# A change to a kernel

A Trainium2 kernel in raw Bass. Each change is traced through the code before it is run; then its result is given, and at the end why.

## The inputs

From the reference program:

~~~python
kernel_name = 'mk_macaron_d1_jaxref_r8_55cd96'
~~~

The reference program's inputs, by name, type and shape:

~~~text
L0_attn_x: float32 [8, 512, 128]
L0_attn_w_qkv: float32 [3072, 128]
L0_attn_w_fproj: float32 [64, 32]
L0_attn_b_fproj: float32 [64]
L0_attn_w_out: float32 [128, 1024]
L0_attn_b_out: float32 [128]
L0_ffn_gate_w: float32 [8, 128]
L0_ffn_we_gate: float32 [8, 128, 128]
L0_ffn_we_up: float32 [8, 128, 128]
L0_ffn_we_down: float32 [8, 128, 128]
L0_ffn_ws_gate: float32 [256, 128]
L0_ffn_ws_up: float32 [256, 128]
L0_ffn_ws_down: float32 [128, 256]
~~~

## The kernel

This version passes the check below. Parts that the changes do not touch are left out, as marked.

~~~python
from contextlib import ExitStack
import concourse.bass as bass
from concourse import mybir
F32 = mybir.dt.float32
F32R = mybir.dt.float32r
BF16 = mybir.dt.bfloat16
I32 = mybir.dt.int32
ALU = mybir.AluOpType
ACT = mybir.ActivationFunctionType
AX = mybir.AxisListType
P = 128
B, T, D = 8, 512, 128
TT = T // P
HEADS, DH = 16, 64
INNER = HEADS * DH
PAIRS = HEADS // 2
NF = 32
E, NSH, TOPK = 8, 2, 2
GROUPS = NSH + E
CAPACITY = -(-5 * B * T * TOPK // (4 * E))
# ... lines 21 to 23 left out
PARTS = 4
# ... lines 25 to 33 left out
class Steps:
    def __init__(self, eng, sem, base=0):
        self.eng, self.sem, self.base, self.n = eng, sem, base, 0
    def mark(self, ins):
        ins.then_inc(self.sem, 1)
        self.n += 1
    def wait(self):
        self.eng.wait_ge(self.sem, self.base + self.n)
    def link(self, ins):
        self.mark(ins)
        self.wait()
def macaron(nc, x, w_gate_up, w_down, gate_t, w_qk, w_v, w_out, b_out, fproj, bproj,
            rope, fourier, consts, consts_b, sel, out):
    with ExitStack() as ctx:
# ... lines 48 to 51 left out
        x_tok = sb("x_tok", [P, B, TT, D])
# ... lines 53 to 56 left out
        gate_w = sb("gate_w", [P, E])
        gate_hi = sb("gate_hi", [P, E], F32R)
        gate_lo = sb("gate_lo", [P, E], F32R)
        qk_hi = sb("qk_hi", [P, PAIRS, PARTS, P], F32R)
        qk_lo = sb("qk_lo", [P, PAIRS, PARTS, P], F32R)
# ... lines 62 to 64 left out
        bo = sb("bo", [P, 1])
        rope_t = sb("rope_t", [P, 2, T])
        fenc = sb("fenc", [P, 2, T])
        ident = sb("ident", [P, P])
        ident_b = sb("ident_b", [P, P], BF16)
        before_b = sb("before_b", [P, P], BF16)
        ones_b = sb("ones_b", [P, P], BF16)
        lower = sb("lower", [P, E, E])
        sel_b = sb("sel_b", [P, E, P], BF16)
        x_hi = sb("x_hi", [P, T], F32R)
        x_lo = sb("x_lo", [P, T], F32R)
# ... lines 76 to 87 left out
        st_qk = work[:, 0:PAIRS * PARTS * P].rearrange("p (a b n) -> p a b n", a=PAIRS, b=PARTS)
# ... lines 89 to 107 left out
        rope_tmp = sb("rope_tmp", [P, PARTS, T])
# ... lines 109 to 115 left out
        fourier_s, fproj_s = work[0:NF, free:free + T], work[0:NF, free + T:free + T + P]
        bproj_s = sb("bproj_s", [P, 1])
        bank = [ctx.enter_context(nc.psum_tensor(f"bank{i}", [P, T], F32)) for i in range(8)]
        in_x, in_ffn, in_att, in_small = sem("in_x"), sem("in_ffn"), sem("in_att"), sem("in_small")
        in_first, in_fourier, in_x0 = sem("in_first"), sem("in_fourier"), sem("in_x0")
        consts_ready = sem("consts_ready")
        w_hi_ready, w_lo_ready = sem("w_hi_ready"), sem("w_lo_ready")
        fenc_ps, fenc_ready = sem("fenc_ps"), sem("fenc_ready")
        dve_step = {ph: sem(f"dve_step_{ph}") for ph in ("setup", "f1", "att", "f2")}
        stored = sem("stored")
        q_split = sem("q_split")
        k_own_low = sem("k_own_low")
        k_far_high = sem("k_far_high")
        block = ctx.enter_context(nc.Block())
# ... lines 130 to 154 stand in the diff
            act.wait_ge(fenc_ps, 1)
            nc.scalar.activation(fenc[:, 1, :], bank[6][:], ACT.Identity, bias=bproj_s[:, 0:1]).then_inc(fenc_ready, 1)
            act.wait_ge(fenc_ready, 1)
            nc.scalar.activation(fenc[:, 0, :], fenc[:, 1, :], ACT.Copy, scale=QSCALE).then_inc(fenc_ready, 1)
        def ffn_weights_high(act):
            act.wait_ge(in_ffn, 32)
            nc.scalar.activation(gu_hi[:].rearrange("p g n -> p (g n)"), st_gu, ACT.Copy).then_inc(w_hi_ready, 1)
            nc.scalar.activation(down_hi[:].rearrange("p g n -> p (g n)"), st_down, ACT.Copy).then_inc(w_hi_ready, 1)
        def setup_dve(dve):
            nc.vector.memset(ones_b[:], 1.0).then_inc(consts_ready, 1)
            nc.vector.memset(comb_t[:], 0.0).then_inc(consts_ready, 1)
        def gate_low(dve):
            dve.wait_ge(w_hi_ready, 1)
            nc.vector.tensor_tensor(gate_lo[:], gate_w[:], gate_hi[:], ALU.subtract).then_inc(w_lo_ready, 1)
        def gate_up_low(dve):
            dve.wait_ge(w_hi_ready, 2)
            nc.vector.tensor_tensor(gu_lo[:].rearrange("p g n -> p (g n)"), st_gu,
                                    gu_hi[:].rearrange("p g n -> p (g n)"), ALU.subtract).then_inc(w_lo_ready, 1)
        def down_low(dve):
            dve.wait_ge(w_hi_ready, 3)
            nc.vector.tensor_tensor(down_lo[:].rearrange("p g n -> p (g n)"), st_down,
                                    down_hi[:].rearrange("p g n -> p (g n)"), ALU.subtract).then_inc(w_lo_ready, 1)
        def setup_pe(pe):
            pe.wait_ge(in_fourier, 48)
            nc.tensor.matmul(bank[6][:], fproj_s, fourier_s, start=True, stop=True).then_inc(fenc_ps, 1)
        def norm_stage(steps, n, xb):
            even, odd = stats[:, :, 0:3], stats[:, :, 3:6]
            steps.wait()
            if n == 0:
                for t in range(TT):
                    steps.mark(nc.vector.bn_stats(stats[:, t, :], xb(t)))
            elif n == 1:
                steps.mark(nc.vector.tensor_tensor(mv[:, :, 0], even[:, :, 1], odd[:, :, 1], ALU.add))
                steps.mark(nc.vector.tensor_tensor(mv[:, :, 1], even[:, :, 1], odd[:, :, 1], ALU.subtract))
                steps.mark(nc.vector.tensor_tensor(ve[:], even[:, :, 2], odd[:, :, 2], ALU.add))
            elif n == 2:
                steps.mark(nc.vector.tensor_scalar(mean[:], mv[:, :, 0], 0.5, None, ALU.mult))
                steps.mark(nc.vector.tensor_scalar(rs[:], ve[:], 1.0 / D, EPS, ALU.mult, ALU.add))
                steps.mark(nc.vector.tensor_tensor(nt[:, 0, :], mv[:, :, 1], mv[:, :, 1], ALU.mult))
            elif n == 3:
                steps.mark(nc.vector.scalar_tensor_tensor(ve[:], nt[:, 0, :], 0.25, rs[:], ALU.mult, ALU.add))
            elif n == 4:
                steps.mark(nc.vector.tensor_scalar(rsi[:], ve[:].bitcast(I32), 1, None, ALU.logical_shift_right))
            elif n == 5:
                steps.mark(nc.vector.tensor_scalar(rs[:].bitcast(I32), rsi[:], -1, RSQRT_MAGIC, ALU.mult, ALU.add))
            elif n < LN_STAGES - 1:
                if n % 3 == 0:
                    steps.mark(nc.vector.tensor_tensor(nt[:, 0, :], ve[:], rs[:], ALU.mult))
                    steps.mark(nc.vector.tensor_scalar(nt[:, 2, :], rs[:], -0.5, None, ALU.mult))
                elif n % 3 == 1:
                    steps.mark(nc.vector.tensor_tensor(nt[:, 1, :], nt[:, 0, :], rs[:], ALU.mult))
                else:
                    steps.mark(nc.vector.scalar_tensor_tensor(rs[:], nt[:, 1, :], -3.0, nt[:, 2, :],
                                                              ALU.add, ALU.mult))
            else:
                for t in range(TT):
                    last = nc.vector.tensor_scalar(xn[:, t, :], xb(t), mean[:, t:t + 1], rs[:, t:t + 1],
                                                   ALU.subtract, ALU.mult)
                    if t < TT - 1:
                        steps.mark(last)
                return last
        def layer_norm(steps, xb):
            for n in range(LN_STAGES):
                last = norm_stage(steps, n, xb)
            return last
        def ffn(tag, last, follow=None):
            s = {n: sem(f"{tag}_{n}") for n in (
                "xn_ready", "xt_ps", "x_hi_ready", "x_lo_ready", "logits_t", "logits_copied", "logits",
                "shifted", "exps", "masks", "pos", "comb_parts", "comb_ps", "comb_ready", "gu_ps", "silu",
                "gated", "weight_ps", "hidden", "hid_hi_ready", "hid_lo_ready", "y_ps", "y_copied",
                "yt_ps", "x_done")}
            G, U, C = (bank[0], bank[1]), (bank[2], bank[3]), (bank[4], bank[5])
            Y, M = bank[6], bank[7]
            YT = C[1]
            M_log = M[:, 0:TT * E]
            M_comb = M[0:SPLIT3 * E, 0:T // 2].bitcast(BF16)
            step_sem, route_sem = dve_step[tag], sem(f"{tag}_route_step")
            x2_hi, x2_lo = q_st[:, 0], q_st[:, 1]
            hid = work[:, 4096 + INNER:4096 + INNER + NH * T].rearrange("p (n t) -> p n t", n=NH)
            y_f, log_t = rope_tmp[:, 0, :], rope_tmp[:, 1, :]
            LAG_Y = 4
# ... lines 236 to 241 stand in the diff
            def groups(eng, step, end):
                for k in range(OPEN):
                    step(0, k, False, True)
                with eng.Fori(0, B - 1) as b:
                    for k in range(OPEN, GROUPS):
                        step(b, k, True, True)
                    for k in range(OPEN):
                        step(b + 1, k, True, True)
                for k in range(OPEN, GROUPS):
                    step(B - 1, k, True, False)
                end(B)
            def group(b, k):
# ... lines 254 to 258 left out
            def pe(pe):
                def front(b):
                    pe.wait_ge(s["xn_ready"], b + 1)
                    for t in range(TT):
                        ins = nc.tensor.transpose(M[:, t * P:(t + 1) * P], xn[:, t, :], ident[:])
                    ins.then_inc(s["xt_ps"], 1)
                def gate(b):
                    pe.wait_ge(s["x_hi_ready"], b + 1)
                    pe.wait_ge(s["x_lo_ready"], b + 1)
                    for n, (w, a) in enumerate(((gate_hi, x2_hi), (gate_hi, x2_lo), (gate_lo, x2_hi))):
                        ins = nc.tensor.matmul(M[0:E, :], w[:], of_batch(a, b), start=(n == 0), stop=(n == 2))
                    ins.then_inc(s["logits_t"], 1)
                def turn_logits(b):
                    pe.wait_ge(s["logits_copied"], b + 1)
                    for t in range(TT):
                        ins = nc.tensor.transpose(M[:, t * P:(t + 1) * P], log_t[:, t * P:(t + 1) * P], ident[:])
                    ins.then_inc(s["logits"], 1)
                def gate_up(b, k, before, more):
                    if k == 0:
                        pe.wait_ge(s["x_lo_ready"], b + 1)
                    for dst, j, read in ((G[k % 2], 0, "silu"), (U[k % 2], GROUPS, "gated")):
# ... lines 280 to 283 left out
                        for n, (w, a) in enumerate(((gu_hi, x2_hi), (gu_lo, x2_hi), (gu_hi, x2_lo))):
# ... lines 285 to 287 left out
                def positions(b):
                    pe.wait_ge(s["masks"], b + 1)
                    nc.tensor.matmul(M_log, before_b[:], mask_b[:].rearrange("p t e -> p (t e)"),
# ... lines 291 to 298 left out
                def combine_t(b):
                    pe.wait_ge(s["comb_parts"], b + 1)
                    for t in range(TT):
                        ins = nc.tensor.transpose(M_comb[:, t * P:(t + 1) * P],
                                                  comb3[:, t, :, :].rearrange("p a e -> p (a e)"), ident_b[:])
                    ins.then_inc(s["comb_ps"], 1)
                def weights(b, k):
# ... lines 306 to 312 left out
                    nc.tensor.matmul(C[k % 2][:], sel_b[:, e, :], comb_t[:],
                                     start=True, stop=True).then_inc(s["weight_ps"], 1)
                def project(b, k, before):
# ... lines 316 to 318 left out
                    for n, (w, a) in enumerate(((down_hi, hid_hi), (down_lo, hid_hi), (down_hi, hid_lo))):
                        ins = nc.tensor.matmul(Y[:], w[:, k, :], a[:, k % 2, :], start=(k == 0 and n == 0),
                                               stop=(k == GROUPS - 1 and n == 2))
                    ins.then_inc(s["y_ps"], 1)
                def transpose_y(b):
                    pe.wait_ge(s["y_copied"], b)
                    pe.wait_ge(s["hidden"], b * E)
                    for t in range(TT):
                        ins = nc.tensor.transpose(YT[:, t * P:(t + 1) * P], y_f[:, t * P:(t + 1) * P], ident[:])
                    ins.then_inc(s["yt_ps"], 1)
                def between(b, k, before, more):
                    if k == GATE_AT and more:
                        gate(b + 1)
                    if k < 2 and before:
                        weights(b - 1, GROUPS + k - 2)
                    if k - 2 >= NSH:
                        weights(b, k - 2)
                    if k == POSITIONS_AT:
                        positions(b)
                    if before or k >= LAG_Y:
                        project(*behind(b, k, LAG_Y), before)
                def step(b, k, before, more):
                    gate_up(b, k, before, more)
                    if k == COMBINE_AT:
                        combine_t(b)
                    if k == 3 and before:
                        transpose_y(b)
                    if follow and not more:
                        follow["tensor"](pe, k)
                    if more:
                        if k == FRONT_AT:
                            front(b + 1)
                        if k == LOGITS_AT:
                            turn_logits(b + 1)
                def end(b):
                    weights(b - 1, GROUPS - 2)
                    weights(b - 1, GROUPS - 1)
                    for k in range(LAG_Y):
                        project(*behind(b, k, LAG_Y), True)
                    transpose_y(b)
                if tag == "f1":
                    pe.wait_ge(in_first, 32)
                    front(0)
# ... lines 362 to 368 stand in the diff
                else:
                    pe.wait_ge(att["x_done"], B)
                    front(0)
                    gate(0)
                    turn_logits(0)
                groups(pe, step, end)
            def act(act):
                def x_high(b):
                    act.wait_ge(s["xt_ps"], b + 1)
                    nc.scalar.activation(of_batch(x2_hi, b), M[:], ACT.Copy).then_inc(s["x_hi_ready"], 1)
                def copy_logits(b):
                    act.wait_ge(s["logits_t"], b + 1)
                    nc.scalar.activation(log_t, M[:], ACT.Copy).then_inc(s["logits_copied"], 1)
# ... lines 382 to 398 left out
                def copy_y(b):
                    act.wait_ge(s["y_ps"], b * GROUPS)
                    nc.scalar.activation(y_f, Y[:], ACT.Copy, scale=0.5).then_inc(s["y_copied"], 1)
# ... lines 402 to 423 left out
                if tag == "f1":
# ... lines 425 to 427 left out
                if tag == "f2":
                    act.wait_ge(q_split, B * PAIRS)
                    act.wait_ge(k_own_low, B * PAIRS)
                    act.wait_ge(k_far_high, B * PAIRS)
                groups(act, step, end)
            def dve(dve):
# ... lines 434 to 437 left out
                def x_low(b):
                    dve.wait_ge(s["x_hi_ready"], b + 1)
                    nc.vector.tensor_tensor(of_batch(x2_lo, b), M[:], of_batch(x2_hi, b),
                                            ALU.subtract).then_inc(s["x_lo_ready"], 1)
                def route_stage(n, b):
# ... lines 443 to 454 left out
                    elif n == 4:
                        routed.mark(tt(big(2), big(1), per_e(small_t(2)), ALU.mult))
# ... lines 457 to 461 left out
                    elif n == 6:
                        routed.mark(tt(pair_ge[:], pair_ge[:], lower[:].unsqueeze(1).broadcast_to([P, TT, E, E]),
                                      ALU.mult))
# ... lines 465 to 470 left out
                    elif n == 10:
                        dve.wait_ge(s["masks"], b + 1)
                        routed.mark(tt(big(4), big(2), mask_b[:], ALU.mult))
# ... lines 474 to 481 left out
                    elif n == 14:
                        routed.mark(tt(big(5), big(4), per_e(small_t(5)), ALU.mult))
                    elif n == 15:
                        dve.wait_ge(s["pos"], b + 1)
                        routed.mark(nc.vector.scalar_tensor_tensor(big(6), before_it, float(CAPACITY), big(5),
                                                                  ALU.is_lt, ALU.mult))
# ... lines 488 to 502 left out
                def gated(b, k, before):
# ... lines 504 to 512 left out
                    nc.vector.tensor_tensor(dst, act_g[:, k % 2, :], U[k % 2][:],
                                            ALU.mult).then_inc(s["gated"], 1)
                def weighted(b, k):
# ... lines 516 to 519 left out
                    nc.vector.tensor_tensor(hid[:, k % NH, :], prod[:, k % 2, :], C[k % 2][:],
                                            ALU.mult).then_inc(s["hidden"], 1)
                def residual(b):
                    dve.wait_ge(s["yt_ps"], b)
                    xb = x_tok[:, bass.ds(b - 1, 1), :, :].rearrange("p a t d -> p (a t d)")
                    nc.vector.tensor_tensor(xb, YT[:], xb, ALU.add).then_inc(s["x_done"], 1)
                    dve.wait_ge(s["x_done"], b)
                def norm_and_route(norms, b_norm, routes, b_route):
                    for n in range(max(len(norms), len(routes))):
                        if n < len(routes):
                            route_stage(routes[n], b_route)
                        if n < len(norms):
                            ins = norm_stage(steps, norms[n], x_tile(b_norm & (B - 1)))
                            if ins is not None:
                                ins.then_inc(s["xn_ready"], 1)
                def step(b, k, before, more):
                    if k == 3 and before:
                        residual(b)
                    gated(b, k, before)
                    if k == 0 and before:
# ... lines 540 to 555 stand in the diff
                        follow["low"](dve, b)
                    if follow and not more:
                        follow["vector"](dve, k)
                def end(b):
                    weighted(b - 1, GROUPS - 1)
                    residual(b)
                steps, routed = Steps(dve, step_sem), Steps(dve, route_sem)
                routed.mark(nc.vector.memset(count[:], 0.0))
                routed.mark(nc.vector.memset(count_b[:], 0.0))
                if tag == "f1":
                    dve.wait_ge(in_x0, 16)
                    layer_norm(steps, lambda t: x_tok[:, 0, t, :]).then_inc(s["xn_ready"], 1)
                    gate_low(dve)
                    x_low(0)
# ... lines 570 to 578 stand in the diff
                    route_stage(0, 0)
                    route_stage(1, 0)
                for k in (7, 8, 9):
                    norm_and_route((), 1, ROUTE_EARLY_AT[k], 0)
                for k in range(OPEN):
                    step(0, k, False, True)
                first, first_routed = steps.n, routed.n
                with dve.Fori(0, B - 1) as b:
                    steps = Steps(dve, step_sem, b * LN_STEPS + first)
                    routed = Steps(dve, route_sem, b * ROUTE_STEPS + first_routed)
                    for k in range(OPEN, GROUPS):
                        step(b, k, True, True)
# ... lines 591 to 593 left out
                for k in range(OPEN, GROUPS):
                    step(B - 1, k, True, False)
                end(B)
            def pool(pool):
# ... lines 598 to 605 left out
                with pool.Fori(0, B - 1) as b:
# ... lines 607 to 610 left out
                for k in range(2, GROUPS):
                    hidden_low(B - 1, k, True)
            def sync(sp):
                if last:
                    with sp.Fori(0, B) as b:
                        sp.wait_ge(s["x_done"], b + 1)
                        sp.dma_start(out[bass.ds(b, 1)].rearrange("a (t p) d -> p (a t) d", p=P),
                                     x_tok[:, bass.ds(b, 1)].rearrange("p a t d -> p (a t) d")).then_inc(stored, 16)
                    sp.wait_ge(stored, 16 * B)
            early_steps = []
            def early_norm(dve, n):
                if n == 0:
                    early_steps.append(Steps(dve, step_sem))
# ... lines 624 to 630 stand in the diff
                "v_ps", "v_ready", "scores", "maxes", "probs", "pt_ps", "pt_ready", "o_ps",
                "rec_ready", "rec_t_ps", "rec_t_ready", "rec_ps", "rec_copied", "o_ready",
                "y_ps", "y_copied", "yt_ps", "x_done")}
            S, PT = (bank[0], bank[1]), (bank[2], bank[3])
            O, R, J, Y = bank[4], bank[5], bank[6], bank[7]
            R_t = R[0:SPLIT3 * UNITS, 0:P // 2].bitcast(BF16)
            y_end = prob[:, 0, :]
            rec_t = comb_t[:, 0:P]
            step_sem, pool_step = dve_step["att"], sem("pool_step")
            ORDER = (2, 3, 0, 1)
            OWN = (slice(0, DH), slice(DH, P))
            FAR = (slice(DH, P), slice(0, DH))
            PARTS_AT = {0: (0,), 1: (1,), 2: (2, 3)}
            PART_BANK = (J, R, J, R)
            V_BANK = (Y, O, PT[0], PT[1])
# ... lines 646 to 652 stand in the diff
            REC_STEPS = 5
# ... lines 654 to 670 stand in the diff
                                     scale=QSCALE).then_inc(w_hi_ready, 1)
            def qk_low(dve, b):
                dve.wait_ge(w_hi_ready, b + 4)
                pair = bass.ds(b, 1)
                nc.vector.tensor_tensor(qk_lo[:, pair, 2:4], st_qk[:, pair, 2:4], qk_hi[:, pair, 2:4], ALU.subtract)
                nc.vector.scalar_tensor_tensor(qk_lo[:, pair, 0:2], st_qk[:, pair, 0:2], QSCALE,
                                               qk_hi[:, pair, 0:2], ALU.mult, ALU.subtract).then_inc(w_lo_ready, 1)
            def early_act(act, k):
                if k in (FILL_AT + 1, FILL_AT + 2):
                    cols = slice((k - FILL_AT - 1) * T, (k - FILL_AT) * T)
                    nc.scalar.activation(v_hi[:, cols], st_v[:, cols], ACT.Copy).then_inc(w_hi_ready, 1)
                if k == EARLY_FRONT:
# ... lines 683 to 694 stand in the diff
                    nc.vector.tensor_tensor(v_lo[:, cols], st_v[:, cols], v_hi[:, cols],
                                            ALU.subtract).then_inc(w_lo_ready, 1)
# ... lines 697 to 702 stand in the diff
                with eng.Fori(0, B - 1) as b:
                    for j in range(OPEN, PAIRS):
                        pair(b, j, 2, True)
                    for j in range(OPEN):
                        pair(b + 1, j, 2, True)
                for j in range(OPEN, PAIRS):
                    pair(B - 1, j, 2, False)
                end(B - 1)
            def unit_of(b, j, u):
# ... lines 712 to 718 stand in the diff
                def roped(b, j, i):
                    pe.wait_ge(s["roped"], b * (PAIRS * PARTS) + (j * PARTS + i + 1))
                def project(b, j, i):
                    if i >= 2:
                        roped(b, j, i - 2)
                    for n, (w, a) in enumerate(((qk_hi, x_hi), (qk_lo, x_hi), (qk_hi, x_lo))):
                        ins = nc.tensor.matmul(PART_BANK[i][:], w[:, j % PAIRS, ORDER[i], :], a[:],
                                               start=(n == 0), stop=(n == 2))
                    ins.then_inc(s["qk_ps"], 1)
                def values(b, half, t, to=J):
                    if t and to is J:
                        pe.wait_ge(s["v_ready"], b * (2 * TT) + (half * TT + t))
                    cols = slice(half * T, (half + 1) * T)
                    tok = slice(t * P, (t + 1) * P)
                    for n, (a, w) in enumerate(((x_hi, v_hi), (x_lo, v_hi), (x_hi, v_lo))):
                        ins = nc.tensor.matmul(to[:], a[:, tok], w[:, cols], start=(n == 0), stop=(n == 2))
                    ins.then_inc(s["v_ps"], 1)
                def scores(b, j, u, first):
# ... lines 737 to 743 left out
                    for i, k in enumerate((k_hh, k_ll)):
# ... lines 745 to 747 left out
                def transposes(b, j, u, first=False):
# ... lines 749 to 751 left out
                    for k in range(TT):
                        ins = nc.tensor.transpose(PT[u % 2][:, k * P:(k + 1) * P],
                                                  prob[:, u % NP, k * P:(k + 1) * P], ident[:])
# ... lines 755 to 766 left out
                def transpose_reciprocals(b, j):
                    pe.wait_ge(s["rec_ready"], b * PAIRS + (j + 1))
                    nc.tensor.transpose(R_t, rec3[:, j % 2].rearrange("p a h t -> p (a h t)"), ident_b[:])\
                      .then_inc(s["rec_t_ps"], 1)
                def reciprocals(b, j):
                    pe.wait_ge(s["rec_t_ready"], b * PAIRS + (j + 1))
                    for qt in range(TT):
                        for h in range(2):
                            ins = nc.tensor.matmul(R[h * DH:(h + 1) * DH, qt * P:(qt + 1) * P],
                                                   sel_b[:, h * TT + qt, 0:DH], rec_t, start=True, stop=True)
                    ins.then_inc(s["rec_ps"], 1)
                def project_out(b, j):
                    pe.wait_ge(s["o_ready"], b * PAIRS + (j + 1))
                    j = j % PAIRS
                    nc.tensor.matmul(Y[:], wo[:, j, :], o_t[:, j % 2, :], start=(j == 0),
                                     stop=(j == PAIRS - 1)).then_inc(s["y_ps"], 1)
                def transpose_y(b, y):
                    pe.wait_ge(s["y_copied"], b)
                    for t in range(TT):
                        ins = nc.tensor.transpose(Y[:, t * P:(t + 1) * P], y[:, t * P:(t + 1) * P], ident[:])
                    ins.then_inc(s["yt_ps"], 1)
                def pair(b, j, before, more):
                    nxt = more or j < PAIRS - 1
                    batch_before = not (isinstance(b, int) and b == 0)
                    for u in range(UNITS):
                        scores(b, j, u, before == 0)
                        if nxt:
                            if u == 0 and j == PAIRS - 1:
                                pe.wait_ge(s["x_lo_ready"], b + 2)
# ... lines 796 to 799 left out
                            for i in PARTS_AT.get(u, ()):
                                project(b, j + 1, i)
                        if (j, u) == (FRONT_PAIR, FRONT_UNIT) and more:
                            roped(b, j + 1, 2)
                            front(b + 1)
                        if j in V_PAIR and u in V_AT and (more or j != PAIRS - 1):
                            if u == V_AT[0]:
                                roped(b, j + 1, 2)
# ... lines 808 to 814 left out
                        if before and u == 5:
                            if nxt:
                                roped(b, j + 1, 3)
                            transpose_reciprocals(b, j - 1)
                        if before == 2 and u == 6:
                            if j == 2 and batch_before:
                                pe.wait_ge(s["x_done"], b)
# ... lines 822 to 825 left out
                            transpose_y(b, y_t)
                def end(b):
                    j = PAIRS - 1
                    for u in range(UNITS - LAG, UNITS):
                        transposes(b, j, u)
                    pe.wait_ge(s["rec_copied"], b * PAIRS + j)
                    transpose_reciprocals(b, j)
                    project_out(b, j - 1)
                    for k in range(TT):
                        apply_v(b, j, k)
                    reciprocals(b, j)
                    project_out(b, j)
# ... lines 838 to 848 stand in the diff
            def act(act):
                def x_high(b):
                    act.wait_ge(s["xt_ps"], b + 1)
                    nc.scalar.activation(x_hi[:], J[:], ACT.Copy).then_inc(s["x_hi_ready"], 1)
                def values(b, half, t, of=J):
                    act.wait_ge(s["v_ps"], b * (2 * TT) + (half * TT + t + 1))
                    nc.scalar.activation(v_all[:, t, half * T:(half + 1) * T], of[:], ACT.Copy)\
                      .then_inc(s["v_ready"], 1)
                def exponentials(b, j, u, first):
                    act.wait_ge(s["maxes"], unit_of(b, j, u + 1))
                    if not first or u >= NP:
                        act.wait_ge(s["pt_ps"], unit_of(b, j, u + 1 - NP))
# ... lines 861 to 869 left out
                def far_high(b, j):
                    act.wait_ge(s["added"], b * (2 * PAIRS) + (2 * j + 1))
                    for h in range(2):
                        ins = nc.scalar.activation(k_hh[FAR[h], j % 2, h, :], rope_tmp[OWN[h], 2, :], ACT.Copy)
# ... lines 874 to 877 left out
                def spread_reciprocals(b, j, before):
# ... lines 879 to 881 left out
                    nc.scalar.activation(rec_all[:], R[:], ACT.Copy).then_inc(s["rec_copied"], 1)
                def copy_y(b, to):
                    act.wait_ge(s["y_ps"], b * PAIRS)
                    nc.scalar.activation(to, Y[:], ACT.Identity, bias=bo[:, 0:1]).then_inc(s["y_copied"], 1)
# ... lines 886 to 913 left out
                act.wait_ge(w_lo_ready, W_ALL)
# ... lines 915 to 918 left out
            def dve(dve):
                def x_low(b):
                    dve.wait_ge(s["x_hi_ready"], b + 1)
                    nc.vector.tensor_tensor(x_lo[:], J[:], x_hi[:], ALU.subtract).then_inc(s["x_lo_ready"], 1)
                def rope_part(b, j, i):
                    dve.wait_ge(s["qk_ps"], b * (PAIRS * PARTS) + (j * PARTS + i + 1))
                    nc.vector.tensor_tensor(rope_tmp[:, ORDER[i], :], PART_BANK[i][:], rope_t[:, ORDER[i] % 2, :],
                                            ALU.mult).then_inc(s["roped"], 1)
                def k_own_high(b, j):
                    dve.wait_ge(s["added"], b * (2 * PAIRS) + (2 * j + 1))
                    for h in range(2):
                        ins = nc.vector.tensor_copy(k_hh[OWN[h], j % 2, h, :], rope_tmp[OWN[h], 2, :])
                    ins.then_inc(s["own_high"], 1)
                def k_far_low(b, j):
                    dve.wait_ge(s["own_high"], b * PAIRS + (j + 1))
                    for h in range(2):
                        steps.mark(nc.vector.tensor_tensor(k_ll[FAR[h], j % 2, h, :], rope_tmp[OWN[h], 2, :],
                                                           k_hh[OWN[h], j % 2, h, :], ALU.subtract))
                def q_high(b, j):
                    dve.wait_ge(s["added"], b * (2 * PAIRS) + (2 * j + 2))
                    for h in range(2):
                        steps.mark(nc.vector.tensor_copy(q_st[OWN[h], j % 2, h, :], rope_tmp[OWN[h], 0, :]))
                def q_low(b, j):
                    steps.wait()
                    for h in range(2):
                        ins = nc.vector.tensor_tensor(q_st[FAR[h], j % 2, h, :], rope_tmp[OWN[h], 0, :],
# ... lines 945 to 965 left out
                def normalise(b, j):
                    dve.wait_ge(s["o_ps"], b * PAIRS + (j + 1))
                    dve.wait_ge(s["rec_copied"], b * PAIRS + (j + 1))
                    nc.vector.tensor_tensor(o_t[:, j % 2, :], O[:], rec_all[:], ALU.mult).then_inc(s["o_ready"], 1)
                def residual(b):
                    dve.wait_ge(s["yt_ps"], b)
                    which = slice(b - 1, b) if isinstance(b, int) else bass.ds(b - 1, 1)
                    xb = x_tok[:, which, :, :].rearrange("p a t d -> p (a t d)")
                    nc.vector.tensor_tensor(xb, Y[:], xb, ALU.add).then_inc(s["x_done"], 1)
                    dve.wait_ge(s["x_done"], b)
                def pair(b, j, before, more):
                    nxt = more or j < PAIRS - 1
                    batch_before = not (isinstance(b, int) and b == 0)
                    for u in range(UNITS):
# ... lines 980 to 982 left out
                        if nxt:
                            for i in PARTS_AT.get(u, ()):
                                rope_part(b, j + 1, i)
                            {3: k_own_high, 4: k_far_low, 5: q_high, 6: q_low}.get(u, nothing)(b, j + 1)
# ... lines 987 to 994 left out
                        if more and (j, u) in NORM_AT:
                            ins = norm_stage(steps, NORM_AT.index((j, u)), x_tile(b + 1))
                            if ins is not None:
                                ins.then_inc(s["xn_ready"], 1)
                        if not more and (j, u) in NORM_AT:
                            ffn2["early_norm"](dve, NORM_AT.index((j, u)))
                def end(b):
                    j = PAIRS - 1
                    normalise(b, j - 1)
                    for n in range(REC_STEPS):
                        reciprocals(b, j, n)
# ... lines 1006 to 1014 stand in the diff
                q_high(0, 0)
                q_low(0, 0)
                for j in range(OPEN):
                    pair(0, j, min(j, 2), True)
                first = steps.n
                per = LN_STEPS + (REC_STEPS - 1 + 4) * PAIRS
                with dve.Fori(0, B - 1) as b:
                    steps = Steps(dve, step_sem, b * per + first)
                    for j in range(OPEN, PAIRS):
                        pair(b, j, 2, True)
                    for j in range(OPEN):
                        pair(b + 1, j, 2, True)
                    assert steps.n == per, (steps.n, per)
                steps = Steps(dve, step_sem, (B - 1) * per + first)
                for j in range(OPEN, PAIRS):
                    pair(B - 1, j, 2, False)
                end(B - 1)
            def pool(pool):
                def rotate(g, parity):
                    tmp = lambda part: rope_tmp[:, part, :]
                    steps = Steps(pool, pool_step, g * 3)
                    pool.wait_ge(s["roped"], g * PARTS + 2)
                    steps.link(nc.gpsimd.tensor_tensor(tmp(3), tmp(3), fenc[:, 1, :], ALU.add))
                    nc.gpsimd.tensor_tensor(tmp(2), tmp(2), tmp(3), ALU.add).then_inc(s["added"], 1)
                    pool.wait_ge(s["roped"], g * PARTS + PARTS)
# ... lines 1040 to 1049 left out
                with pool.Fori(0, B * PAIRS // 2) as two:
                    rotate(two * 2, 0)
                    rotate(two * 2 + 1, 1)
            return dict(tensor=pe, scalar=act, vector=dve, gpsimd=pool, x_done=s["x_done"],
                        early=dict(tensor=early_pe, scalar=early_act, vector=early_dve, fill_at=FILL_AT,
                                   high=qk_high, low=qk_low))
        def x_tile(b):
            return lambda t: x_tok[:, bass.ds(b, 1), t, :].rearrange("p a d -> p (a d)")
        att = attention()
        ffn1, ffn2 = ffn("f1", False, follow=att["early"]), ffn("f2", True)
        @block.sync
        def _(sp):
            setup_sync(sp)
            ffn2["sync"](sp)
        @block.scalar
        def _(act):
            setup_act(act)
            ffn1["scalar"](act)
# ... lines 1068 to 1070 left out
        def _(dve):
            setup_dve(dve)
            ffn1["vector"](dve)
# ... lines 1074 to 1076 left out
        def _(pe):
            setup_pe(pe)
            ffn1["tensor"](pe)
# ... lines 1080 to 1082 left out
        def _(pool):
            ffn1["gpsimd"](pool)
            att["gpsimd"](pool)
            ffn2["gpsimd"](pool)
def kernel(L0_attn_x, L0_attn_w_qkv, L0_attn_w_fproj, L0_attn_b_fproj, L0_attn_w_out, L0_attn_b_out,
# ... lines 1088 to 1098 left out
    qk = qk.reshape(PARTS, PAIRS, P, D).transpose(3, 1, 0, 2)
# ... lines 1100 to 1103 left out
    fproj = a(L0_attn_w_fproj).T
# ... lines 1105 to 1109 left out
    rope = np.stack([cos, sin]).astype(np.float32)
    rope = np.concatenate([rope, rope], axis=1).transpose(1, 0, 2)
    nf = np.arange(1, NF // 2 + 1, dtype=np.float32)
    fa = (nf[:, None] * pos[None, :]).astype(np.float64)
    fourier = np.concatenate([np.sin(fa), np.cos(fa)]).astype(np.float32)
    ident = np.eye(P, dtype=np.float32)
    lower = np.zeros((P, P), np.float32)
    lower[:, :E * E] = (np.arange(E)[None, :] < np.arange(E)[:, None]).reshape(-1)
    before = np.triu(np.ones((P, P), np.float32), 1)
    sel = np.zeros((P, E, P), np.float32)
    for r in range(SPLIT3 * E):
        sel[r, r % E] = 1.0
    bf = ml_dtypes.bfloat16
    arrays = {
# ... lines 1124 to 1126 left out
        "gate_t": a(L0_ffn_gate_w).T,
# ... lines 1128 to 1130 left out
        "b_out": a(L0_attn_b_out)[:, None],
        "fproj": np.concatenate([fproj, fproj], axis=1),
        "bproj": np.concatenate([a(L0_attn_b_fproj)] * 2)[:, None],
        "rope": rope.reshape(P, -1),
        "fourier": fourier,
        "consts": np.stack([ident, lower]),
        "consts_b": np.stack([before, ident]).astype(bf),
        "sel": sel.reshape(P, -1).astype(bf),
# ... lines 1139 to 1141 left out
    for name, v in arrays.items():
        v = np.ascontiguousarray(v)
        inputs[f"in_{name}"] = v
        args.append(nc.dram_tensor(f"in_{name}", v.shape, mybir.dt.from_np(v.dtype), kind="ExternalInput").ap())
    out = nc.dram_tensor("out", (B, T, D), F32, kind="ExternalOutput").ap()
# ... lines 1147 to 1149 left out
~~~

## The check

Each version is built for the chip and then run in the instruction-level simulator with its race detector on. The run must end, and the outputs must be finite and agree with the reference within bounds. A version can fail by a data race, a semaphore race, a deadlock, NaN or inf, wrong values, a read of memory that it has not written, or a refusal by the build. The simulator fills memory that was never written with NaN and refuses most reads of bytes that still belong to an earlier tile.

## Change 1, to the kernel above

~~~diff
--- before.py
+++ after.py
@@ -130,25 +130,25 @@
         progs = {e: [] for e in ("sync", "scalar", "vector", "tensor", "gpsimd")}
         def setup_sync(sp):
             sp.dma_start(x_tok[:, 0], x[0].rearrange("(t p) d -> p t d", p=P)).then_inc(in_x0, 16)
+            sp.dma_start(ident[:], consts[0]).then_inc(in_first, 16)
+            sp.dma_start(gate_w[:], gate_t).then_inc(in_first, 16)
             sp.dma_start(st_gu, w_gate_up).then_inc(in_ffn, 16)
+            sp.dma_start(fourier_s, fourier).then_inc(in_fourier, 16)
+            sp.dma_start(fproj_s, fproj).then_inc(in_fourier, 16)
+            sp.dma_start(bproj_s[:], bproj).then_inc(in_fourier, 16)
+            sp.dma_start(lower[:].rearrange("p a b -> p (a b)"), consts[1][:, 0:E * E]).then_inc(in_small, 16)
             sp.dma_start(st_down, w_down).then_inc(in_ffn, 16)
+            sp.dma_start(before_b[:], consts_b[0]).then_inc(in_small, 16)
+            sp.dma_start(ident_b[:], consts_b[1]).then_inc(in_small, 16)
+            sp.dma_start(sel_b[:].rearrange("p e m -> p (e m)"), sel).then_inc(in_small, 16)
             for b in range(1, B):
                 sp.dma_start(x_tok[:, b], x[b].rearrange("(t p) d -> p t d", p=P)).then_inc(in_x, 16)
             sp.dma_start(work[:, 0:PAIRS * PARTS * P], w_qk).then_inc(in_att, 16)
             sp.dma_start(st_v, w_v).then_inc(in_att, 16)
             sp.dma_start(wo[:].rearrange("p g d -> p (g d)"), w_out).then_inc(in_att, 16)
+            sp.dma_start(rope_t[:].rearrange("p a t -> p (a t)"), rope).then_inc(in_att, 16)
+            sp.dma_start(bo[:], b_out).then_inc(in_att, 16)
         def setup_act(act):
-            act.dma_start(ident[:], consts[0]).then_inc(in_first, 16)
-            act.dma_start(gate_w[:], gate_t).then_inc(in_first, 16)
-            act.dma_start(fourier_s, fourier).then_inc(in_fourier, 16)
-            act.dma_start(fproj_s, fproj).then_inc(in_fourier, 16)
-            act.dma_start(bproj_s[:], bproj).then_inc(in_fourier, 16)
-            act.dma_start(before_b[:], consts_b[0]).then_inc(in_small, 16)
-            act.dma_start(ident_b[:], consts_b[1]).then_inc(in_small, 16)
-            act.dma_start(lower[:].rearrange("p a b -> p (a b)"), consts[1][:, 0:E * E]).then_inc(in_small, 16)
-            act.dma_start(sel_b[:].rearrange("p e m -> p (e m)"), sel).then_inc(in_small, 16)
-            act.dma_start(rope_t[:].rearrange("p a t -> p (a t)"), rope).then_inc(in_small, 16)
-            act.dma_start(bo[:], b_out).then_inc(in_small, 16)
             act.wait_ge(in_first, 32)
             nc.scalar.activation(gate_hi[:], gate_w[:], ACT.Copy).then_inc(w_hi_ready, 1)
             act.wait_ge(in_fourier, 48)
@@ -236,6 +236,7 @@
             OPEN = 4
             NORM_EARLY_AT = {5: range(0, 1), 6: range(1, 4), 7: range(4, 7), 8: range(7, 9), 9: range(9, 11)}
             NORM_AT = {0: range(11, 13), 1: range(13, 15), 2: range(15, 16)}
+            NORM_FIRST_AT = {0: range(0, 4), 1: range(4, 10), 2: range(10, 16)}
             ROUTE_EARLY_AT = {6: range(0, 2), 7: range(2, 5), 8: range(5, 6), 9: range(6, 8)}
             ROUTE_AT = {0: range(8, 14), 1: range(14, 20)}
             FRONT_AT, GATE_AT, LOGITS_AT, EXP_AT, POSITIONS_AT, COMBINE_AT = 4, 6, 6, 7, 2, 3
@@ -362,7 +363,7 @@
                     pe.wait_ge(w_lo_ready, 1)
                     gate(0)
                     turn_logits(0)
-                    pe.wait_ge(in_small, 16 * 6)
+                    pe.wait_ge(in_small, 16 * 4)
                     pe.wait_ge(consts_ready, 2)
                     pe.wait_ge(w_lo_ready, 3)
                     pe.wait_ge(fenc_ready, 1)
@@ -540,16 +541,15 @@
                         weighted(b - 1, GROUPS - 1)
                     if k - 1 >= NSH:
                         weighted(b, k - 1)
-                    if k == 0 and not before:
-                        if tag == "f1":
-                            dve.wait_ge(in_x, 16 * (B - 1))
-                        for early in NORM_EARLY_AT:
-                            norm_and_route(NORM_EARLY_AT[early], 1, (), 0)
+                    if k == 0 and not before and tag == "f1":
+                        down_low(dve)
+                        dve.wait_ge(in_x, 16 * (B - 1))
                     if more:
                         if k == FRONT_AT:
                             x_low(b + 1)
                         norm_and_route(NORM_EARLY_AT.get(k, ()), b + 2, ROUTE_EARLY_AT.get(k, ()), b + 1)
-                        norm_and_route(NORM_AT.get(k, ()), b + 1, ROUTE_AT.get(k, ()), b)
+                        norm_and_route((NORM_AT if before else NORM_FIRST_AT).get(k, ()), b + 1,
+                                       ROUTE_AT.get(k, ()), b)
                     if k == COMBINE_AT - 1:
                         combine_ready(b, before)
                     if follow and k == follow["fill_at"]:
@@ -570,9 +570,8 @@
                     gate_up_low(dve)
                     route_stage(0, 0)
                     route_stage(1, 0)
-                    down_low(dve)
-                    dve.wait_ge(in_small, 16 * 6)
-                    dve.wait_ge(w_lo_ready, 3)
+                    dve.wait_ge(in_small, 16 * 4)
+                    dve.wait_ge(w_lo_ready, 2)
                 else:
                     steps.n = LN_STEPS
                     x_low(0)
@@ -624,7 +623,8 @@
                 ins = norm_stage(early_steps[0], n, lambda t: x_tok[:, 0, t, :])
                 if ins is not None:
                     ins.then_inc(s["xn_ready"], 1)
-            return dict(tensor=pe, scalar=act, vector=dve, gpsimd=pool, sync=sync, early_norm=early_norm, x_done=s["x_done"])
+            return dict(tensor=pe, scalar=act, vector=dve, gpsimd=pool, sync=sync, early_norm=early_norm, x_done=s["x_done"],
+                        xn_ready=s["xn_ready"])
         def attention():
             s = {n: sem(f"att_{n}") for n in (
                 "xn_ready", "xt_ps", "x_hi_ready", "x_lo_ready", "qk_ps", "roped", "added", "own_high",
@@ -646,7 +646,6 @@
             PV_AT = {3: 0, 4: 1, 5: 2, 7: 3}
             V_AT = (3, 4, 5, 6)
             V_PAIR = {PAIRS - 1: 0, 2: 1}
-            OPEN_AT = 4
             OPEN = 3
             FRONT_PAIR, FRONT_UNIT = PAIRS - 2, 4
             NORM_AT = [(j, u) for j in range(OPEN, FRONT_PAIR) for u in (1, 3, 5, 6, 7)] + [(FRONT_PAIR, 1)]
@@ -654,17 +653,25 @@
             nothing = lambda b, j: None
             W_ALL = 3 + PAIRS + 2
             FILL_AT = 5
-            EARLY_NORM = {4: range(0, 4), 5: range(4, 7), 6: range(7, 11), 7: range(11, 16)}
-            EARLY_FRONT = 8
-            early_steps = []
+            EARLY_FRONT = 5
+            EARLY_PARTS = {7: 0, 8: 1}
             def early_pe(pe, k):
+                if k in EARLY_PARTS:
+                    i = EARLY_PARTS[k]
+                    pe.wait_ge(w_lo_ready, 4)
+                    pe.wait_ge(s["x_lo_ready"], 1)
+                    if i:
+                        pe.wait_ge(s["roped"], i)
+                    for n, (w, a) in enumerate(((qk_hi, x_hi), (qk_lo, x_hi), (qk_hi, x_lo))):
+                        ins = nc.tensor.matmul(Y[:], w[:, 0, ORDER[i], :], a[:], start=(n == 0), stop=(n == 2))
+                    ins.then_inc(s["qk_ps"], 1)
                 if k == EARLY_FRONT:
-                    pe.wait_ge(s["xn_ready"], 1)
+                    pe.wait_ge(ffn1["xn_ready"], B + 1)
                     for t in range(TT):
                         ins = nc.tensor.transpose(Y[:, t * P:(t + 1) * P], xn[:, t, :], ident[:])
                     ins.then_inc(s["xt_ps"], 1)
             def qk_high(act, b):
-                act.wait_ge(in_att, 48)
+                act.wait_ge(in_att, 16 * 5)
                 pair = bass.ds(b, 1)
                 nc.scalar.activation(qk_hi[:, pair, 2:4], st_qk[:, pair, 2:4], ACT.Copy)
                 nc.scalar.activation(qk_hi[:, pair, 0:2], st_qk[:, pair, 0:2], ACT.Copy,
@@ -683,12 +690,6 @@
                     act.wait_ge(s["xt_ps"], 1)
                     nc.scalar.activation(x_hi[:], Y[:], ACT.Copy).then_inc(s["x_hi_ready"], 1)
             def early_dve(dve, k):
-                if k == OPEN_AT:
-                    early_steps.append(Steps(dve, step_sem))
-                for n in EARLY_NORM.get(k, ()):
-                    ins = norm_stage(early_steps[0], n, lambda t: x_tok[:, 0, t, :])
-                    if ins is not None:
-                        ins.then_inc(s["xn_ready"], 1)
                 if k in (FILL_AT + 1, FILL_AT + 2):
                     cols = slice((k - FILL_AT - 1) * T, (k - FILL_AT) * T)
                     dve.wait_ge(w_hi_ready, 3 + PAIRS + k - FILL_AT)
@@ -697,6 +698,11 @@
                 if k == EARLY_FRONT:
                     dve.wait_ge(s["x_hi_ready"], 1)
                     nc.vector.tensor_tensor(x_lo[:], Y[:], x_hi[:], ALU.subtract).then_inc(s["x_lo_ready"], 1)
+                if k in EARLY_PARTS:
+                    i = EARLY_PARTS[k]
+                    dve.wait_ge(s["qk_ps"], i + 1)
+                    nc.vector.tensor_tensor(rope_tmp[:, ORDER[i], :], Y[:], rope_t[:, ORDER[i] % 2, :],
+                                            ALU.mult).then_inc(s["roped"], 1)
             def pairs(eng, pair, end):
                 for j in range(OPEN):
                     pair(0, j, min(j, 2), True)
@@ -712,7 +718,7 @@
                 return b * (PAIRS * UNITS) + (j * UNITS + u)
             def pe(pe):
                 def front(b):
-                    pe.wait_ge(s["xn_ready"], b + 1)
+                    pe.wait_ge(s["xn_ready"], b)
                     for t in range(TT):
                         ins = nc.tensor.transpose(J[:, t * P:(t + 1) * P], xn[:, t, :], ident[:])
                     ins.then_inc(s["xt_ps"], 1)
@@ -838,11 +844,10 @@
                     transpose_y(b + 1, y_end)
                 pe.wait_ge(w_lo_ready, W_ALL)
                 pe.wait_ge(s["x_lo_ready"], 1)
-                for i in range(PARTS):
-                    if i == 1:
+                for i in range(len(EARLY_PARTS), PARTS):
+                    if PART_BANK[i] is R:
                         pe.wait_ge(ffn1["x_done"], B)
                     project(0, 0, i)
-                roped(0, 0, 2)
                 for t in range(TT):
                     values(0, 0, t, V_BANK[t])
                 pairs(pe, pair, end)
@@ -1006,9 +1011,8 @@
                     normalise(b, j)
                     residual(b + 1)
                 assert len(NORM_AT) == LN_STAGES
-                steps = early_steps[0]
-                dve.wait_ge(w_lo_ready, W_ALL)
-                for i in range(PARTS):
+                steps = Steps(dve, step_sem)
+                for i in range(len(EARLY_PARTS), PARTS):
                     rope_part(0, 0, i)
                 k_own_high(0, 0)
                 k_far_low(0, 0)
~~~

### Trace

1. The diff, hunk by hunk.
 - setup_sync/setup_act: eleven loads move from the ACT queue to the SP queue. `rope_t` and `bo` now increment `in_att` (five increments) and `in_small` keeps four.
 - `NORM_FIRST_AT` is new: norm stages 0–15 at k = 0, 1, 2.
 - FFN PE preamble: the `in_small` wait goes from 96 to 64. The `w_lo_ready` 3 line is context and is unchanged.
 - FFN DVE `step`: the early catch-up norms at k = 0 go; `down_low(dve)` comes in for f1, and the `in_x` wait stays. The norm table is now chosen by `before`.
 - FFN DVE preamble: `down_low` goes, the `in_small` wait becomes 64, and the `w_lo_ready` wait drops from 3 to 2.
 - The return dict gains `xn_ready`. Attention's `OPEN_AT`, `EARLY_NORM` and `early_steps` go.
 - `early_pe`: the front comes at k = 5 on `ffn1["xn_ready"]` B+1, and parts 0 and 1 of pair 0 go into bank 7 at k = 7, 8. `qk_high` waits for 80.
 - `early_dve`: the norm goes and rope parts 0 and 1 come in.
 - Attention `front` waits for `b` rather than `b + 1`. The prologues start at part 2, and `roped(0, 0, 2)` and DVE's `w_lo_ready` `W_ALL` wait go.

2. DMA counts. `in_first`: `ident` and `gate_w`, 32, matches the waits. `in_fourier`: three loads, 48. `in_small`: `lower`, `before_b`, `ident_b`, `sel_b`, 64, and both waits now say `16 * 4`. `in_att`: w_qk, w_v, w_out, rope, b_out, 80, and `qk_high` waits for `16 * 5`. Every wait is for the full total, which the Trainium skill's DMA page says is the only value that means all data has landed. The counts agree.

3. Who increments `w_lo_ready`, in order? The printed producers are all on DVE: `gate_low` (1), `gate_up_low` (2), `down_low` (3), then `qk_low` for eight pairs (4 to 11) and the two v parts (12, 13). `W_ALL = 3 + PAIRS + 2` = 13 agrees with this list, so no unseen increment is left over. The value 3 can come only from `down_low`, or after it.

4. Where does `down_low` now stand? In the f1 preamble DVE runs `layer_norm`, `gate_low`, `x_low(0)`, `gate_up_low`, route stages 0 and 1, `dve.wait_ge(in_small, 16 * 4)`, `dve.wait_ge(w_lo_ready, 2)`, then `norm_and_route((), 1, ROUTE_EARLY_AT[k], 0)` for k = 7, 8, 9. Those route stages need `logits` from PE, which come from `turn_logits(0)`, ahead of PE's later waits. DVE then enters `step(0, 0, False, True)`. Its body is `if k == 3 and before: residual(b)` (skipped), then `gated(b, k, before)` without a condition, and only afterwards `if k == 0 and not before and tag == "f1": down_low(dve)`.

5. What does `gated(0, 0, False)` need? Its printed end is `nc.vector.tensor_tensor(dst, act_g[:, k % 2, :], U[k % 2][:], ALU.mult)`. For k = 0 it reads `act_g[:, 0]` and `U[0]` = bank 2. Bank 2 is filled by PE's `gate_up(0, 0, ...)`, and `act_g` by ACT from G = bank 0, also a product of that same `gate_up`. The opening lines of `gated` are left out, but the operands cannot exist before PE runs `gate_up(0, 0)`. A correct read therefore has to wait for it, and `s` carries `silu` and `gu_ps` for this hand-off.

6. What does PE need before `gate_up(0, 0)`? The f1 preamble is printed whole in the hunk: `pe.wait_ge(w_lo_ready, 1)`, `gate(0)`, `turn_logits(0)`, `pe.wait_ge(in_small, 16 * 4)`, `pe.wait_ge(consts_ready, 2)`, `pe.wait_ge(w_lo_ready, 3)`, `pe.wait_ge(fenc_ready, 1)`, then `groups(pe, step, end)`. The first matmul of gate_up group 0 is in `groups`, behind `w_lo_ready` >= 3.

7. Closing the loop by hand. DVE has made `w_lo_ready` = 2 when it reaches `step(0, 0)`. PE has passed `w_lo_ready` 1, done the logits, and stands at `w_lo_ready` >= 3. DVE stands in `gated(0, 0)` for the product of `gate_up(0, 0)`. ACT stands at its silu for k = 0, which needs bank 0 from the same matmuls. Could another engine raise `w_lo_ready`? ACT raises `w_hi_ready` only, and `qk_low` and the v parts come later on the same DVE stream, at k >= 5. Nothing breaks the ring. Before the change `down_low` ran in the DVE preamble, ahead of the first `gated`, so 3 was reached without PE's groups. The relaxed wait of 2 on DVE was carried through; PE's wait was not.

8. Remaining places, norm counts first. Before the Fori, the steps are one full `layer_norm` plus stages 0–15 from `NORM_FIRST_AT` for batch 1: two full norms, as the removed early ranges plus `NORM_AT` gave. Inside the loop `before` is True, so early 0–10 and `NORM_AT` 11–15 add one norm per trip. At b = B-2 the early stages take batch B, masked by `b_norm & (B - 1)` to `x_tok` batch 0, whose residual was waited for long before. `xn_ready` of f1 thus reaches B+1 = 9 in `step(B-1, 2)`, which `early_pe` at k = 5 asks for.

9. Bank 7 in the early front at k = 5: the usual `front(b + 1)` uses the same bank at k = 4, after `combine_t` at k = 3 and the weights of k = 4. The opening lines of `weights`, where a combine wait would stand, are left out, so nothing more can be claimed there.

10. Early parts. Part 1 on PE waits for `roped` 1 before rewriting Y, and part 0 waits for `x_lo_ready` 1. In the later prologue part 2 goes to J = bank 6, and PE has passed `y_copied` B in `transpose_y(B)`. Part 3 goes to R = bank 5, guarded by `ffn1["x_done"]` B. `values` into Y follows part 3, whose `roped(0, 0, 1)` waits for `roped` 2, so the early rope reads of bank 7 are done. Attention's first own `xn_ready` increment is for batch 1, which fits `front(1)` waiting for 1.

11. Weighing. The early-part and norm changes hold on the printed lines. The fault met first is at the start of f1's first group: PE waits for the third `w_lo_ready`, which DVE gives only after `gated(0, 0)`, which needs PE's matmuls behind that wait. It does not depend on timing. The forecast is a deadlock among PE, ACT and DVE before any FFN output. The only unseen support is the wait at the head of `gated`.

Verdict before the run: it deadlocks (chance of passing: 3 in 100).

### Result

The version deadlocked.

~~~text
DeadlockException: Deadlock detected!
simulate(): machine quiescent with 11 timeline(s) still parked — deadlock:
  Core 0: DVE waits for ACT, ACT waits for PE, PE waits for DVE.
  The program has branches, so an instruction said to be still to come may never run.
  Core 0: DVE is stuck at I-1638 (TensorTensor, kernel.py:514): f1_silu (Sem162) is 0 and must be >= 1. ACT I-117 (Activation, kernel.py:390) would add 1, but ACT is stuck at it; 19 more instructions would add to it.
  Core 0: ACT is stuck at I-117 (Activation, kernel.py:390): f1_gu_ps (Sem161) is 0 and must be >= 1. PE I-4009 (Matmult, kernel.py:286) would add 1, but comes 6 instructions after I-4003, where PE is stuck; 19 more instructions would add to it.
  Core 0: PE is stuck at I-4003 (EventSemaphore, just before kernel.py:286): w_lo_ready (Sem109) is 2 and must be >= 3. DVE I-1640 (TensorTensor, kernel.py:175) would add 1, but comes 1 instruction after I-1638, where DVE is stuck; 4 more instructions would add to it.
  Core 0: PL is stuck at I-6
~~~

## Trying a fix

Steps 6 and 7 found this fault: PE I-4003 holds for `w_lo_ready` 3, now 2; DVE I-1640, the increment at line 175 in `down_low`, follows stuck I-1638, which needs `f1_silu`; ACT I-117 needs `f1_gu_ps`, which PE withholds.

~~~diff
--- before.py
+++ after.py
@@ -340,4 +340,6 @@
                         project(*behind(b, k, LAG_Y), before)
                 def step(b, k, before, more):
+                    if tag == "f1" and k == OPEN - 1 and not before:
+                        pe.wait_ge(w_lo_ready, 3)
                     gate_up(b, k, before, more)
                     if k == COMBINE_AT:
@@ -366,5 +368,5 @@
                     pe.wait_ge(in_small, 16 * 4)
                     pe.wait_ge(consts_ready, 2)
-                    pe.wait_ge(w_lo_ready, 3)
+                    pe.wait_ge(w_lo_ready, 2)
                     pe.wait_ge(fenc_ready, 1)
                 else:
~~~

The value 2 covers `gu_lo`, so PE can make group 0 and release `gated(0, 0)` and then `down_low`. The wait for 3 still precedes the first `project` at k = 4, which reads `down_lo` and `down_hi`, and increment 4 comes only behind later groups. The main risk is left-out layout: `st_down` is now read after `gated(0, 0)` has written, and would be damaged if the two shared bytes. The moved norms and early parts are also untested, so a hidden fault remains possible. Chance of passing: 77 in 100.

The patched version passed the check.

The patched version passed, so the ring is gone in the simulator; it was not run on a chip. The patch cures the fault and keeps `down_low` behind `gated(0, 0)`. The wait for 3 stands one group earlier than the first `project` needs, ahead of `gate_up(0, 3)`; the head of `project` could perhaps hold it instead (not tried). The call of `between`, from which that `project` comes, stands in left-out lines. The forecast's fear about `st_down`, whose place is left out, did not show. No run tested the two hunks apart.

## Why change 1 failed

The rule is in the code: a wait must not stand ahead of work that its own increment depends on. Before the change, `down_low` in DVE's preamble stood ahead of the first `gated`, so the third increment needed nothing from PE's groups, and PE's early wait was harmless. A chip would hang too (not run): the Trainium skill's page on debugging hangs lists unsatisfiable semaphore waits as a cause.

The trace in hindsight. The forecast was right, and steps 4 to 7 decided it. Step 11 overstates: the head of `gated` is not the only unseen support, since ACT's silu wait (kernel.py:390) and PE's `gu_ps` increment (kernel.py:286) also stand in left-out lines. Recounts hold: `W_ALL` is 3 + 8 + 2 = 13, the loads total 32, 48, 64 and 80, and f1's `xn_ready` reaches 9 in `step(B-1, 2)`. Step 6 calls PE's f1 preamble printed whole in the hunk, but its first two lines, `pe.wait_ge(in_first, 32)` and `front(0)`, are printed only in the kernel text; the argument does not change. Step 5 inferred a wait in the left-out head of `gated`; I-1638's wait on `f1_silu` settles it. Step 7's silu wait on ACT is likewise confirmed by I-117. Step 9 left a doubt about bank 7 at the unseen head of `weights`. The failing run stops too early to test it; the patched version keeps those lines and passes the check. The trace named no second fault, and none showed.

To carry over. When a producer call is moved later in one engine's stream, list every wait for its increment on the other engines, and check that none stands ahead of work that the producer's new predecessors need.
